# A change to a kernel

A Trainium2 kernel in raw Bass. Each change is traced through the code before it is run; then its result is given, and at the end why.

## The inputs

From the reference program:

~~~python
kernel_name = 'mk_adj_preln_d1_adj_r2_cb8bfc'
_drawn_inputs = setup_inputs
def setup_inputs(seed: int=0):
    np.random.seed(seed)
    _w = jnp.asarray
    def _rec_inputs():
        import jax
        import jax.numpy as jnp
        _gk = jax.random.key(seed)
        x = -0.0002928 + 1 * jax.random.normal(jax.random.fold_in(_gk, 1), (4096, 256), jnp.float32)
        _a = jax.random.bernoulli(jax.random.fold_in(_gk, 2), 0.000976562, (4096, 4096))
        adj = _a.astype(jnp.int32)
        return (x, adj)
    x, adj = _rec_inputs()
    def _L0_gnn_setup():
        import jax, jax.numpy as jnp
        import numpy as np
        N_X, N_NEIGH, D_IN, D_HID, D_OUT = (4096, 4096, 256, 32, 128)
        NEG_BIG = -9000000000000000.0
        key = jax.random.key(seed)
        ks = jax.random.split(key, 16)
        s_in = 1.0 / np.sqrt(D_IN)
        s_hid = 1.0 / np.sqrt(D_HID)
        return {'x': jax.random.normal(ks[0], (N_X, D_IN), jnp.float32), 'neigh': jax.random.normal(ks[1], (N_NEIGH, D_IN), jnp.float32), 'adj': jax.random.randint(ks[2], (N_X, N_NEIGH), 0, 2, jnp.int32), 'Wx1': jax.random.uniform(ks[3], (D_IN, D_HID), jnp.float32, -s_in, s_in), 'bx1': jnp.zeros((D_HID,), jnp.float32), 'Wx2': jax.random.uniform(ks[4], (D_HID, D_HID), jnp.float32, -s_hid, s_hid), 'bx2': jnp.zeros((D_HID,), jnp.float32), 'Wn1': jax.random.uniform(ks[5], (D_IN, D_HID), jnp.float32, -s_in, s_in), 'bn1': jnp.zeros((D_HID,), jnp.float32), 'Wn2': jax.random.uniform(ks[6], (D_HID, D_HID), jnp.float32, -s_hid, s_hid), 'bn2': jnp.zeros((D_HID,), jnp.float32), 'Wv': jax.random.uniform(ks[7], (D_IN, D_OUT), jnp.float32, -s_in, s_in), 'bv': jnp.zeros((D_OUT,), jnp.float32), 'Wfx': jax.random.uniform(ks[8], (D_IN, D_OUT), jnp.float32, -s_in, s_in), 'bfx': jnp.zeros((D_OUT,), jnp.float32)}
    _L0_gnn_all = _L0_gnn_setup()
    _L0_gnn_in = {k: v for k, v in _L0_gnn_all.items() if k in ('neigh', 'Wx1', 'bx1', 'Wx2', 'bx2', 'Wn1', 'bn1', 'Wn2', 'bn2', 'Wv', 'bv', 'Wfx', 'bfx')}
    del _L0_gnn_all
    return {'x': x, 'adj': adj, 'L0_gnn_neigh': _L0_gnn_in['neigh'], 'L0_gnn_Wx1': _L0_gnn_in['Wx1'], 'L0_gnn_bx1': _L0_gnn_in['bx1'], 'L0_gnn_Wx2': _L0_gnn_in['Wx2'], 'L0_gnn_bx2': _L0_gnn_in['bx2'], 'L0_gnn_Wn1': _L0_gnn_in['Wn1'], 'L0_gnn_bn1': _L0_gnn_in['bn1'], 'L0_gnn_Wn2': _L0_gnn_in['Wn2'], 'L0_gnn_bn2': _L0_gnn_in['bn2'], 'L0_gnn_Wv': _L0_gnn_in['Wv'], 'L0_gnn_bv': _L0_gnn_in['bv'], 'L0_gnn_Wfx': _L0_gnn_in['Wfx'], 'L0_gnn_bfx': _L0_gnn_in['bfx']}
def setup_inputs(seed=0):
    import zlib
    import numpy as np
    out = dict(_drawn_inputs(seed))
    spreads = {'L0_gnn_bx1': (0.0, 2.0),
     'L0_gnn_bx2': (0.0, 0.585),
     'L0_gnn_bn1': (0.0, 2.0),
     'L0_gnn_bn2': (0.0, 2.0),
     'L0_gnn_bv': (0.0, 0.1),
     'L0_gnn_bfx': (0.0, 0.1)}
    factors = {'L0_gnn_Wx1': 8.0, 'L0_gnn_Wx2': 8.0, 'L0_gnn_Wn1': 8.0, 'L0_gnn_Wn2': 8.0}
    for name, (base, spread) in spreads.items():
        noise = np.random.default_rng([zlib.crc32(name.encode()), seed]).standard_normal(out[name].shape)
        drawn = base * np.exp(spread * noise) if base else spread * noise
        out[name] = jnp.asarray(drawn.astype(out[name].dtype))
    for name, factor in factors.items():
        out[name] = (out[name] * factor).astype(out[name].dtype)
    return out
~~~

## The kernel

This version passes the check below. Parts that the changes do not touch are left out, as marked.

~~~python
import concourse.bass as bass
from concourse import mybir
from contextlib import ExitStack
def preln_gnn(nc, x, adj, neighT, wide, hidden, out):
    f32, bf16, f16, i32, u32 = (mybir.dt.float32, mybir.dt.bfloat16, mybir.dt.float16, mybir.dt.int32,
                                mybir.dt.uint32)
    ALU = mybir.AluOpType
    ACT = mybir.ActivationFunctionType
    AX = mybir.AxisListType
    P = 128
    N, D = x.shape
    M = adj.shape[1]
    KD = D // P
    R = 4
    G = N // (P * R)
    NT = N // P
    GW = P * R
    H = hidden.shape[0]
    DO = D // 2
    TW = DO + H
    MC = M // P
    Q = M // 512
    BIG = float(2 ** 100)
    EPS = 1e-5
    CELL = 512
    NK = M // CELL
    SEG = 4
    NC = SEG * 8
    NCAND = 3 * NC
    RANKS = 16
    J = 3
    X = RANKS - J
    CH = 2
    E = R * CH
    EXPBITS = 0x7F800000
    ROWBASE = (127 + 9) * 512
    NONE = 8192
    PKX, PKS, PKR, PKQ = 0, X, X + 1, X + 2
    PKW = X + 2 + H
# ... lines 40 to 43 left out
    PARTS = [[(0, R // 2), (R // 2, R)]] * G
    ROOTS = [(0, 1), (1, 3), (3, 5), (5, 7), (7, 8)]
    ROOTS_BY = [next(n for n, (g0, g1) in enumerate(ROOTS) if g0 <= g < g1) + 1 for g in range(G)]
    PARTS_BY = [sum(len(PARTS[i]) for i in range(g + 1)) for g in range(G)]
    ctx = ExitStack()
    with ctx:
        def sb(name, shape, dt=f32):
            return ctx.enter_context(nc.sbuf_tensor(name, shape, dt))
        def sem(name):
            return ctx.enter_context(nc.semaphore(name))
        table = nc.dram_tensor("table", (M + 1, TW), f32).ap()
# ... lines 55 to 59 left out
        before = sb("before", [P, P], bf16)
# ... lines 61 to 98 left out
        NA = 3
        NB = 3
# ... lines 101 to 137 left out
        NCB = 3
# ... lines 139 to 141 left out
        prod = wide_all[:, 0:R * J * H].rearrange("p (r j h) -> p r j h", r=R, j=J)
        prodx = sb("prodx", [P, E, H])
        rawscore = sb("rawscore", [P, R, J])
# ... lines 145 to 158 left out
        flag = sb("flag", [1, 1], i32)
        spare = colsall[:].rearrange("p b r j w -> p (b r j w)")
        d_adjt = [adjt[b][:] for b in range(2)]
        L = adjt[2][:].bitcast(f32)
        naT = bitsall[:, 1:NB, :].rearrange("p b m -> p (b m)").bitcast(f32)[0:H + 1, :]
        masked = bits[0]
        V = spare[:, 0:MC * DO].rearrange("p (c d) -> p c d", d=DO)
        na = spare[:, MC * DO:MC * TW].rearrange("p (c h) -> p c h", h=H)
        negpart = [spare[:, MC * TW + 512 * k:MC * TW + 512 * (k + 1)] for k in range(2)]
        PT = [spare[:, MC * TW + 512 * (2 + k):MC * TW + 512 * (3 + k)] for k in range(2)]
        d_q = hgrp[:].rearrange("p r d -> p (r d)")[:, 0:R * (H + 1)].rearrange("p (r h) -> p r h", r=R)
        xag = rowsT[0][0:H + 1, 0, :]
        TAIL = MC * TW + 512 * 4
# ... lines 172 to 178 left out
        psS = [ctx.enter_context(nc.psum_tensor(f"psS{b}", [P, 512], f32)) for b in range(2)]
        psT2 = ctx.enter_context(nc.psum_tensor("psT2", [P, 1024], f32))
        psT = [psT2[:, 512 * k:512 * (k + 1)] for k in range(KD)]
        psW = ctx.enter_context(nc.psum_tensor("psW", [P, 1024], f32))
        psE = ctx.enter_context(nc.psum_tensor("psE", [P, 512], f32))
        psO = ctx.enter_context(nc.psum_tensor("psO", [P, 512], f32))
# ... lines 185 to 195 left out
        psCheck = psE[:, 380:381]
# ... lines 197 to 200 left out
        NNW, NXW = 1, 3
# ... lines 202 to 249 left out
        start_made = sem("start_made")
        start_copied = sem("start_copied")
        ends_ready = sem("ends_ready")
        passed_ready = sem("passed_ready")
        pick_ready = sem("pick_ready")
        picked = sem("picked")
        got_ready = sem("got_ready")
        slot_ready = sem("slot_ready")
        slotx_ready = sem("slotx_ready")
        xsum_ready = sem("xsum_ready")
        xindex_ready = sem("xindex_ready")
        pickT_ready = sem("pickT_ready")
        away_from = sem("away_from")
        gathered = [sem(f"gathered{b}") for b in range(NCB)]
        xgathered = [sem(f"xgathered{b}") for b in range(NCB)]
        prod_ready = sem("prod_ready")
        prodx_ready = sem("prodx_ready")
        raw_ready = sem("raw_ready")
        xscore_ready = sem("xscore_ready")
        spread_ready = sem("spread_ready")
        spread_made = sem("spread_made")
        score_ready = sem("score_ready")
        leak_ready = sem("leak_ready")
        masked_ready = sem("masked_ready")
        smax_ready = sem("smax_ready")
        shifted = sem("shifted")
        exp_ready = sem("exp_ready")
        zsum_ready = sem("zsum_ready")
        zinv_ready = sem("zinv_ready")
        pnorm_ready = sem("pnorm_ready")
        back_made = sem("back_made")
# ... lines 281 to 287 left out
        check_step = sem("check_step")
        check_sum = sem("check_sum")
        flag_ready = sem("flag_ready")
        d_table = sem("d_table")
        d_naT = sem("d_naT")
# ... lines 293 to 312 left out
        NPC = 11
        def tiles(g):
            return slice(R * g, R * (g + 1))
        def groups(g0, g1):
            return slice(R * g0, R * g1)
        def exists(g):
            return 0 <= g < G
        block = ctx.enter_context(nc.Block())
        @block.sync
        def _(sp):
            def load_adj(t):
                if t >= NA:
                    sp.wait_ge(adj_read, t - NA + 1)
                sp.dma_start(adjt[t % NA][:], adj_v[t // R, :, t % R, :]).then_inc(adj_loaded[t % NA], 16)
            def load_x(g):
                sp.dma_start(xall[:, tiles(g), :], x_v[g]).then_inc(x_loaded[g], 16)
# ... lines 329 to 331 left out
            def store(g):
                sp.wait_ge(result_ready, g + 1)
                sp.dma_start(out_v[g], xall[:, tiles(g), :]).then_inc(out_stored, 16)
# ... lines 335 to 342 left out
            for t in range(NA + 1, NT):
# ... lines 344 to 346 left out
                if t % R == 1 and t >= 2 * R and t // R + 3 < G:
                    load_x(t // R + 3)
                if t >= 17 and t % R == 1:
                    store((t - 17) // R)
            for g in range(R, G):
                store(g)
            sp.wait_ge(flag_ready, 1)
            incomplete = sp.value_load(flag[0:1, 0:1], min_val=0, max_val=1)
            with sp.If(incomplete != 0):
                sp.dma_start(V, tab_r[:, :, 0:DO]).then_inc(d_table, 16)
# ... lines 357 to 359 left out
                def dense_loads(g, last):
                    sp.wait_ge(d_right, R * g + 1)
                    sp.dma_start(xres, x_v[g, :, :, DO:D]).then_inc(d_xres, 16)
                    for r in range(2, R):
                        sp.wait_ge(d_mask, R * g + r - 1)
                        sp.dma_start(d_adjt[r % 2], adj_v[g, :, r, :]).then_inc(d_adj[r % 2], 16)
                    for r in range(0 if last else 2):
                        sp.wait_ge(d_mask, R * g + r + 3)
                        sp.dma_start(d_adjt[r], adj_v[g + 1, :, r, :]).then_inc(d_adj[r], 16)
# ... lines 369 to 373 left out
        def _(pool):
            nfilled = [0]
            def fill(t, v):
                nc.gpsimd.memset(t, v).then_inc(filled, 1)
                nfilled[0] += 1
            def select(m, op, fill_, base, mult=1, step=-1, n=P):
                pool.wait_ge(filled, nfilled[0])
                nc.gpsimd.affine_select(out=m, in_=m, compare_op=op, fill=fill_, base=base,
                                        pattern=[[step, n]], channel_multiplier=mult).then_inc(filled, 1)
                nfilled[0] += 1
            def count_up(t, n, base, mult=0, step=1):
                nc.gpsimd.iota(t, pattern=[[step, n]], base=base, channel_multiplier=mult,
                               allow_small_or_imprecise_dtypes=True).then_inc(consts_ready, 1)
            def add_values(j):
                pool.wait_ge(tab_ready, j + 1)
                pool.wait_ge(vsum_added, j)
                nc.gpsimd.tensor_tensor(vsum, vsum, tab[j][:, :, 0:DO], ALU.add).then_inc(vsum_added, 1)
            def roots(n):
                g0, g1 = ROOTS[n]
                ts = groups(g0, g1)
                pool.wait_ge(var_ready, R * g1)
                nc.gpsimd.tensor_scalar(vareps[:, ts], meanvar[:, ts, 1], EPS, None, ALU.add).then_inc(vareps_ready, 1)
                pool.wait_ge(vareps_ready, n + 1)
                nc.gpsimd.tensor_tensor(rstd[:, ts], vareps[:, ts], halfneg[:, 0:R * (g1 - g0)], ALU.pow).then_inc(rstd_ready, 1)
            def gather(g):
                b = g % NCB
                def own(r):
                    for j in range(J):
                        nc.gpsimd.indirect_dma_start(cols[b][:, r, j, :], None, table[:, :],
                                                     bass.IndirectOffsetOnAxis(ap=index[g % 2][:, r, j:j + 1], axis=0),
                                                     bounds_check=bound, oob_is_err=False).then_inc(gathered[b], 16)
                def others():
                    pool.wait_ge(xindex_ready, g + 1)
                    for e in range(E):
                        nc.gpsimd.indirect_dma_start(cols[b][:, e // CH, J + e % CH, :], None, table[:, :],
                                                     bass.IndirectOffsetOnAxis(ap=xindex[:, e:e + 1], axis=0),
                                                     bounds_check=bound, oob_is_err=False).then_inc(xgathered[b], 16)
                if g >= NCB:
                    pool.wait_ge(mixed, g - NCB + 1)
                for i, (r0, r1) in enumerate(PARTS[g]):
                    if i == 1 and g in (0, 1, 3, 5):
                        roots((0, 1, 3, 5).index(g) + 1)
                    pool.wait_ge(index_ready, PARTS_BY[g] - len(PARTS[g]) + i + 1)
                    for r in range(r0, r1):
                        if r == 2 and g == G - 1:
                            others()
                        own(r)
                if g < G - 1:
                    others()
            fill(ident[:], 0.0)
            select(ident[:], ALU.not_equal, 1.0, 0)
            fill(vsum, 0.0)
            fill(identb[:], 0.0)
            fill(before[:], 1.0)
            fill(nowhere[:], float(2 ** 20))
            fill(unused[:], -BIG)
            select(identb[:], ALU.not_equal, 1.0, 0)
            select(before[:], ALU.is_ge, 0.0, -1, -1, 1)
            count_up(colcode[:], CELL, 0)
            count_up(colno[:], CH * P, 0)
            count_up(rowno[:], P, 1)
            count_up(colid[:], 1, 0, 1)
            nc.gpsimd.iota(negslot[:], pattern=[[P, CH], [-1, X]], base=0, channel_multiplier=0,
                           allow_small_or_imprecise_dtypes=True).then_inc(consts_ready, 1)
            pool.wait_ge(filled, nfilled[0])
            nc.gpsimd.memset(nowhere[:, 0:1], float(M + 257)).then_inc(consts_ready, 1)
            nc.gpsimd.memset(unused[:, 0:1], 0.0).then_inc(consts_ready, 1)
# ... lines 441 to 446 left out
            for j in range(G):
                add_values(j)
                if j == 5:
                    roots(0)
            pool.wait_ge(vmean_copied, 1)
            nc.gpsimd.dma_start(table[M:M + 1, :], vmean[:]).then_inc(mean_stored, 16)
            for j in range(G):
                pool.wait_ge(table_stored[j], 16)
            pool.wait_ge(mean_stored, 16)
            pool.wait_ge(consts_ready, NPC + 1)
            pool.wait_ge(wide_made, G)
            bound = pool.to_reg(M)
            for g in range(G):
                gather(g)
        @block.tensor
        def _(pe):
            def turn_x(g):
                pe.wait_ge(h_ready, R * (g + 1))
                if g == 0:
                    pe.wait_ge(filled, 2)
                    pe.wait_ge(tab_ready, G)
                if g > 0:
                    pe.wait_ge(T_copied, g)
                    pe.wait_ge(txT_copied, g)
                    pe.wait_ge(q_ready, g)
                for k in range(KD):
                    for r in range(R):
                        last = nc.tensor.transpose(psT[k][:, r * P:(r + 1) * P], hgrp[:, r, k * P:(k + 1) * P], ident[:])
                last.then_inc(turned, 1)
            def wide_n(j):
                pe.wait_ge(n_loaded[j], 16)
                if j >= 2:
                    pe.wait_ge(tab_ready, j - 1)
                for r in range(R):
                    for k in range(KD):
                        o = 512 * (r // 2) + TW * (r % 2)
                        last = nc.tensor.matmul(psN[j % 2][:, o:o + TW], staged[:, j, k, r * P:(r + 1) * P],
                                                wide_w["n"][:, k, :], start=k == 0, stop=k == KD - 1)
                last.then_inc(wide_made, 1)
            def wide_x(g):
                pe.wait_ge(T_copied, g + 1)
                if g == 0:
                    pe.wait_ge(tab_ready, G)
                    pe.wait_ge(bias_ready, 10)
                else:
                    pe.wait_ge(tanh_x, g)
                for r in range(R):
                    o = 512 * (r // 2) + TW * (r % 2)
                    if r % 2 == 0:
                        nc.tensor.matmul(psW[:, o:o + 2 * TW], onesb[:], bias_rows[:].rearrange("p b w -> p (b w)"),
                                         start=True, stop=False)
                    for k in range(KD):
                        last = nc.tensor.matmul(psW[:, o:o + TW], rowsT[g % 2][:, k, r * P:(r + 1) * P],
                                                wide_w["x"][:, k, :], start=False, stop=r % 2 == 1 and k == KD - 1)
                last.then_inc(wide_made, 1)
            def turn_tx(g):
                pe.wait_ge(tanh_x, g + 1)
                nc.tensor.transpose(psTx, tx[:], ident[:]).then_inc(tx_turned, 1)
            def make_q(g):
                pe.wait_ge(txT_copied, g + 1)
                nc.tensor.matmul(psQ, onesrow, qb[:].rearrange("p r h -> p (r h)"), start=True, stop=False)
                nc.tensor.matmul(psQ, txT[:], qw[:].rearrange("p r h -> p (r h)"), start=False,
                                 stop=True).then_inc(q_made, 1)
            def prepare():
                nc.tensor.matmul(psPrep, w2xT, w2nT, start=True, stop=True).then_inc(qw_made, 1)
            def prepare_bias():
                pe.wait_ge(qw_ready, 1 + R)
                nc.tensor.matmul(psPrep[0:1, :], b2x, w2nT, start=True, stop=True).then_inc(qw_made, 1)
            def search(t):
                b, c = t % 2, t % NB
                pe.wait_ge(adj_read, t + 1)
                if t >= 2:
                    pe.wait_ge(cells_kept, SEG * (t - 1))
                nc.tensor.matmul(psS[b][:], ones16[:], colcode[:], start=True, stop=False)
                for k in range(NK):
                    last = nc.tensor.matmul(psS[b][:], bitdiag[:, k, :], bits[c][:, k * CELL:(k + 1) * CELL],
                                            start=False, stop=k == NK - 1)
                last.then_inc(searched, 1)
            def place_extra(g):
                pe.wait_ge(extra_ready, PARTS_BY[g])
                if g > 0:
                    pe.wait_ge(got_ready, g)
                else:
                    pe.wait_ge(vmean_copied, 1)
                    pe.wait_ge(qw_ready, 2 + R)
                nc.tensor.matmul(psStart, before[:], extra[:], start=True, stop=True).then_inc(start_made, 1)
            def pick_extra(g):
                pe.wait_ge(pick_ready, R * (g + 1))
                pe.wait_ge(start_copied, g + 1)
                pe.wait_ge(ends_ready, g + 1)
                pe.wait_ge(pkx_ready, PARTS_BY[g])
                pe.wait_ge(q_ready, g + 1)
                for e in range(E):
                    r, c = e // CH, e % CH
                    last = nc.tensor.matmul(psPick[:, e, :], pick[g % 2][:, r, c * P:(c + 1) * P], pk[:, R * g + r, 0:PKW],
                                            start=True, stop=True)
                last.then_inc(picked, 1)
            def spread_scores(g):
                pe.wait_ge(spread_ready, g + 1)
                pe.wait_ge(pickT_ready, g + 1)
                if g > 0:
                    pe.wait_ge(result_ready, g)
                for e in range(E):
                    last = nc.tensor.matmul(psSpread[:, e // CH, :], pickT[g % 2][:, e, :], spread[:, e, :],
                                            start=e % CH == 0, stop=e % CH == CH - 1)
                last.then_inc(spread_made, 1)
            def give_back(g):
                pe.wait_ge(pnorm_ready, g + 1)
                for e in range(E):
                    r, c = e // CH, e % CH
                    last = nc.tensor.matmul(psBack[:, e, :], pick[g % 2][:, r, c * P:(c + 1) * P], pnorm[:, r, J:RANKS],
                                            start=True, stop=True)
                last.then_inc(back_made, 1)
            def mix(g):
                b = g % NCB
                pe.wait_ge(xweighted, g + 1)
                pe.wait_ge(backx_ready, g + 1)
                for e in range(E):
                    r, c = e // CH, e % CH
                    last = nc.tensor.matmul(psMix[:, r, :], pickT[g % 2][:, e, :], cols[b][:, r, J + c, 0:DO],
                                            start=c == 0, stop=c == CH - 1)
                last.then_inc(mixed, 1)
            def check():
                pe.wait_ge(check_step, 6)
                nc.tensor.matmul(psCheck, onesf[:], badsum[:], start=True, stop=True).then_inc(check_sum, 1)
            def keep_warm(n):
                pe.wait_ge(cells_kept, SEG * NT)
                for k in range(n):
                    nc.tensor.matmul(psS[0][:], bitdiag[:, k % NK, :], bits[(NT - 1) % NB][:, 0:CELL], start=True, stop=True)
# ... lines 576 to 587 left out
            last.then_inc(mean_made, 1)
            prepare_bias()
            turn_x(0)
            search(1)
            wide_x(0)
            search(2)
            turn_tx(0)
            make_q(0)
            search(3)
            place_extra(0)
            search(R)
            pick_extra(0)
            turn_x(1)
            for i in range(-1, G):
                f = i + 2
                if i >= 0 and exists(i + 1):
                    place_extra(i + 1)
                if exists(f):
                    search(R * f + 1)
                if i >= 0 and exists(i + 1):
                    pick_extra(i + 1)
                if exists(i):
                    spread_scores(i)
                if i == G - 1:
                    check()
                    keep_warm(10)
                    pe.wait_ge(prod_ready, G)
                    keep_warm(8)
                if exists(f):
                    search(R * f + 2)
                    wide_x(f)
                if exists(i):
                    give_back(i)
                if i == G - 1:
                    keep_warm(6)
                if exists(f):
                    search(R * f + 3)
                if exists(i):
                    mix(i)
                if exists(f):
                    turn_tx(f)
                    make_q(f)
                if exists(f + 1):
                    search(R * (f + 1))
                    turn_x(f + 1)
            pe.wait_ge(flag_ready, 1)
            incomplete = pe.value_load(flag[0:1, 0:1], min_val=0, max_val=1)
            with pe.If(incomplete != 0):
                pe.wait_ge(result_ready, G)
# ... lines 637 to 644 left out
                with pe.Fori(0, G) as g:
                    pe.wait_ge(d_qcopied, g + 1)
                    pe.sem_inc(pe_gate, 1)
                    for r in range(R):
                        last = nc.tensor.transpose(dbank[5][0:H + 1, r * P:(r + 1) * P], d_q[:, r, :], ident[:])
                    last.then_inc(d_qturned, 1)
                    pe.wait_ge(d_xag, g + 1)
                    for r in range(R):
# ... lines 653 to 659 left out
                        def weights_T(u):
                            pe.wait_ge(d_pt[u % 2], (Q // 2) * t + u // 2 + 1)
                            for c in range(4):
                                last = nc.tensor.transpose(dbank[2 + u % 2][:, c * P:(c + 1) * P],
                                                           L[:, (4 * u + c) * P:(4 * u + c + 1) * P], ident[:])
                            last.then_inc(d_xpose, 1)
# ... lines 666 to 668 left out
                        for u in range(Q):
# ... lines 670 to 672 left out
                            for c in range(4):
                                last = nc.tensor.matmul(dbank[4][:, 0:DO], PT[u % 2][:, c * P:(c + 1) * P], V[:, 4 * u + c, :],
                                                        start=(u == 0 and c == 0), stop=(u == Q - 1 and c == 3))
                        last.then_inc(d_agg, 1)
        @block.scalar
        def _(act):
# ... lines 679 to 683 left out
            def read_adj(t):
                act.wait_ge(adj_loaded[t % NA], 16 * (t // NA + 1))
                if t >= NB:
                    act.wait_ge(searched, t - NB + 1)
                if t == NB - 1:
                    act.wait_ge(vsum_added, 6)
                    for j in range(3, 6):
                        act.wait_ge(table_stored[j], 16)
                nc.scalar.activation(bits[t % NB], adjt[t % NA][:], ACT.Relu,
                                     accum_out=adjsum[:, t:t + 1]).then_inc(adj_read, 1)
            def copy_T(g):
                act.wait_ge(turned, g + 1)
                if g >= 2:
                    act.wait_ge(wide_made, G + g - 1)
                else:
                    act.wait_ge(vsum_added, g + 2)
                    act.wait_ge(table_stored[g + 1], 16)
                nc.scalar.activation(rowsT[g % 2][:].rearrange("p k w -> p (k w)"), psT2[:], ACT.Copy).then_inc(T_copied, 1)
            def tanh_rows(j):
                act.wait_ge(tab_ready, j + 1)
                nc.scalar.activation(tab[j][:, :, DO:TW], tab[j][:, :, DO:TW], ACT.Tanh).then_inc(tanh_n, 1)
                act.wait_ge(tanh_n, j + 1)
                act.dma_start(tab_w[j], tab[j]).then_inc(table_stored[j], 16)
            def normalise(g):
                act.wait_ge(shift_ready, g + 1)
                act.wait_ge(x_loaded[g], 16)
                if g > 0:
                    act.wait_ge(turned, g)
                else:
                    act.wait_ge(vsum_added, 1)
                    act.wait_ge(table_stored[0], 16)
                for r in range(R):
                    t = R * g + r
                    nc.scalar.activation(hgrp[:, r, :], xall[:, t, :], ACT.Relu, scale=rstd[:, t:t + 1],
                                         bias=shift[:, t:t + 1]).then_inc(h_ready, 1)
            def tanh_hid(g):
                act.wait_ge(left_ready, g + 1)
                if g > 0:
                    act.wait_ge(tx_turned, g)
                nc.scalar.activation(tx[:].rearrange("p (a c h) -> p a c h", a=2, c=2), psW_v[:, :, :, DO:TW],
                                     ACT.Tanh).then_inc(tanh_x, 1)
            def copy_txT(g):
                act.wait_ge(tx_turned, g + 1)
                if g > 0:
                    act.wait_ge(q_made, g)
                nc.scalar.activation(txT[:], psTx, ACT.Copy).then_inc(txT_copied, 1)
            def keep_picked(g):
                act.wait_ge(picked, g + 1)
                if g >= 2:
                    act.wait_ge(prodx_ready, g - 1)
                nc.scalar.activation(got[g % 2][:], psPick, ACT.Copy).then_inc(got_ready, 1)
            def extra_rows(g):
                b = g % 2
                act.wait_ge(got_ready, g + 1)
                if g >= 2:
                    act.wait_ge(mixed, g - 1)
                if g == 1:
                    for j in (6, 7):
                        act.wait_ge(table_stored[j], 16)
                for e in range(E):
                    nc.scalar.activation(pickT[b][:, e, :], rowno[:], ACT.Square, bias=got[b][:, e, PKR:PKR + 1]).then_inc(away_from, 1)
                act.wait_ge(away_from, E * (g + 1))
                nc.scalar.activation(pickT[b], pickT[b], ACT.Relu, bias=1.0, scale=-1.0).then_inc(pickT_ready, 1)
            def exponentials(g):
                act.wait_ge(shifted, g + 1)
                nc.scalar.activation(prob[:], masked_s[:], ACT.Exp).then_inc(exp_ready, 1)
# ... lines 750 to 764 left out
            for i in range(-1, G):
# ... lines 766 to 783 left out
                if exists(f + 1):
                    read_adj(R * (f + 1) + 1)
            act.wait_ge(flag_ready, 1)
            incomplete = act.value_load(flag[0:1, 0:1], min_val=0, max_val=1)
            with act.If(incomplete != 0):
# ... lines 789 to 814 left out
        def _(dve):
            def table_rows(j):
                dve.wait_ge(wide_made, j + 1)
                if j == 0:
                    dve.wait_ge(n_weights_loaded, 16 * NNW)
                nc.vector.tensor_tensor(tab[j].rearrange("p (a c) w -> p a c w", a=2), psN_v[j % 2],
                                        bias_n.unsqueeze(1).unsqueeze(1).to_broadcast([P, 2, 2, TW]),
                                        ALU.add).then_inc(tab_ready, 1)
            def moments(g):
                dve.wait_ge(x_loaded[g], 16)
                if g > 0:
                    dve.wait_ge(var_ready, R * g)
                for r in range(R):
                    nc.vector.bn_stats(stats[:, r, :], xall[:, R * g + r, :]).then_inc(stats_ready, 1)
                dve.wait_ge(stats_ready, R * (g + 1))
                for r in range(R):
                    nc.vector.bn_aggr(meanvar[:, R * g + r, :], stats[:, r, :]).then_inc(var_ready, 1)
            def shifts(g):
                dve.wait_ge(rstd_ready, ROOTS_BY[g])
                dve.wait_ge(var_ready, R * (g + 1))
                nc.vector.scalar_tensor_tensor(shift[:, tiles(g)], meanvar[:, tiles(g), 0], -1.0, rstd[:, tiles(g)],
                                               ALU.mult, ALU.mult).then_inc(shift_ready, 1)
            def left_half(g):
                dve.wait_ge(wide_made, G + g + 1)
                dve.wait_ge(h_ready, R * (g + 1))
                xl = xall[:, tiles(g), 0:DO].rearrange("p (a c) w -> p a c w", a=2)
                nc.vector.tensor_tensor(xl, psW_v[:, :, :, 0:DO], xl, ALU.add).then_inc(left_ready, 1)
            def keep_q(g):
                dve.wait_ge(q_made, g + 1)
                nc.vector.tensor_copy(pk[:, tiles(g), PKQ:PKW + 1], psQ.rearrange("p (r h) -> p r h", r=R)).then_inc(q_ready, 1)
            def cells(t):
                g, r = t // R, t % R
                dve.wait_ge(searched, t + 1)
                if g > 0 and r == 0:
                    dve.wait_ge(replaced, R * g)
                for s in range(SEG):
                    w = CELL // SEG
                    nc.vector.max(cand[:, r, 8 * s:8 * s + 8], psS[t % 2][:, s * w:(s + 1) * w]).then_inc(cells_kept, 1)
            def rank(g, part):
# ... lines 854 to 859 left out
                for k in range(2):
                    have = cand[:, r0:r1, k * NC:(k + 1) * NC]
                    if k:
                        dve.wait_ge(rest_ready, 2 * q + k)
                    nc.vector.tensor_scalar(topbits[:, r0:r1], have.bitcast(i32), EXPBITS, None, ALU.bitwise_and).then_inc(bits_split, 1)
                    dve.wait_ge(bits_split, 2 * q + k + 1)
                    nc.vector.tensor_tensor(cand[:, r0:r1, (k + 1) * NC:(k + 2) * NC], have, topbits[:, r0:r1].bitcast(f32),
# ... lines 867 to 876 left out
            def decode(g, part):
# ... lines 878 to 884 left out
                if q > 0:
                    dve.wait_ge(pkx_ready, q)
                nc.vector.tensor_scalar(codebits[:, rs], cb, EXPBITS, None, ALU.bitwise_and).then_inc(code_split, 1)
                nc.vector.tensor_scalar(codeband[:, rs], cb, 23, 9, ALU.logical_shift_right, ALU.logical_shift_left).then_inc(code_split, 1)
                nc.vector.tensor_scalar(taken[:, rs], cd, float(CELL), None, ALU.is_ge).then_inc(taken_ready, 1)
                dve.wait_ge(code_split, 3 * q + 1)
                nc.vector.tensor_tensor(codelow[:, rs], cd, codebits[:, rs].bitcast(f32), ALU.subtract).then_inc(code_split, 1)
# ... lines 892 to 895 left out
                dve.wait_ge(code_split, 3 * q + 3)
                nc.vector.tensor_scalar(coden[:, rs], codelow[:, rs], CELL - 1, None, ALU.bitwise_and).then_inc(coden_ready, 1)
                dve.wait_ge(taken_ready, q + 1)
                nc.vector.tensor_reduce(count[:, ts], taken[:, rs], AX.X, ALU.add).then_inc(counted, 1)
                dve.wait_ge(coden_ready, q + 1)
                nc.vector.scalar_tensor_tensor(place[:, rs], codeband[:, rs], float(-ROWBASE), coden[:, rs], ALU.add, ALU.add).then_inc(place_ready, 1)
                dve.wait_ge(counted, q + 1)
                nc.vector.tensor_scalar(extra[:, rs], count[:, ts], float(-J), 0.0, ALU.add, ALU.max).then_inc(extra_ready, 1)
                dve.wait_ge(place_ready, q + 1)
                dve.wait_ge(away_ready, q + 1)
                nc.vector.tensor_tensor(index[b][:, rs], place[:, rs], away[:, rs], ALU.add).then_inc(index_ready, 1)
                nc.vector.tensor_scalar(pk[:, ts, PKX:PKX + X], place[:, rs, J:RANKS], -1.0, float(NONE), ALU.mult,
                                        ALU.add).then_inc(pkx_ready, 1)
            def extra_places(g):
                b = g % 2
                dve.wait_ge(start_made, g + 1)
                nc.vector.tensor_copy(pk[:, tiles(g), PKS], psStart).then_inc(start_copied, 1)
                nc.vector.tensor_tensor(ends[:, tiles(g)], psStart, extra[:], ALU.add).then_inc(ends_ready, 1)
                dve.wait_ge(ends_ready, g + 1)
                if g > 0:
                    dve.wait_ge(pick_ready, R * g)
                for r in range(R):
                    nc.vector.tensor_scalar(passed[:, r, :], colno[:], ends[:, R * g + r:R * g + r + 1], None,
                                            ALU.is_ge).then_inc(passed_ready, 1)
                for r in range(R):
# ... lines 921 to 923 left out
            def extra_index(g):
# ... lines 925 to 931 left out
                                               ALU.subtract, ALU.is_equal).then_inc(slot_ready, 1)
                dve.wait_ge(slot_ready, g + 1)
                nc.vector.tensor_tensor(slotx[:], slot[b][:], got[b][:, :, PKX:PKX + X], ALU.mult).then_inc(slotx_ready, 1)
                dve.wait_ge(slotx_ready, g + 1)
                nc.vector.tensor_reduce(xsum[:], slotx[:], AX.X, ALU.add).then_inc(xsum_ready, 1)
                dve.wait_ge(xsum_ready, g + 1)
                nc.vector.tensor_scalar(xindex[:], xsum[:], -1.0, float(NONE), ALU.mult, ALU.add).then_inc(xindex_ready, 1)
            def own_products(g):
                b = g % NCB
                dve.wait_ge(gathered[b], 16 * R * J * (g // NCB + 1))
                nc.vector.tensor_tensor(prod, cols[b][:, :, 0:J, DO:TW],
                                        pk[:, tiles(g), PKQ:PKW].unsqueeze(2).to_broadcast([P, R, J, H]),
                                        ALU.mult).then_inc(prod_ready, 1)
            def own_scores(g):
                b = g % NCB
                if g < G - 1:
                    own_products(g)
                dve.wait_ge(xgathered[b], 16 * E * (g // NCB + 1))
                nc.vector.tensor_tensor(prodx[:].rearrange("p (r c) h -> p r c h", c=CH), cols[b][:, :, J:J + CH, DO:TW],
                                        got[g % 2][:, :, PKQ:PKW].rearrange("p (r c) h -> p r c h", c=CH),
                                        ALU.mult).then_inc(prodx_ready, 1)
                def sum_own():
                    dve.wait_ge(prod_ready, g + 1)
                    nc.vector.tensor_reduce(rawscore[:], prod, AX.X, ALU.add).then_inc(raw_ready, 1)
                if g < G - 1:
                    sum_own()
                dve.wait_ge(prodx_ready, g + 1)
                nc.vector.tensor_reduce(xscore[:], prodx[:], AX.X, ALU.add).then_inc(xscore_ready, 1)
                dve.wait_ge(xscore_ready, g + 1)
                nc.vector.tensor_tensor(spread[:], slot[g % 2][:], xscore[:].unsqueeze(2).to_broadcast([P, E, X]),
                                        ALU.mult).then_inc(spread_ready, 1)
                if g == G - 1:
                    dve.wait_ge(check_sum, 1)
                    nc.vector.tensor_scalar(flag[:], psCheck[0:1, :], 0.0, None, ALU.is_gt).then_inc(flag_ready, 1)
                    own_products(g)
                    sum_own()
                dve.wait_ge(raw_ready, g + 1)
                nc.vector.tensor_tensor(score[:, :, 0:J], rawscore[:], pk[:, tiles(g), PKW:PKW + 1].to_broadcast([P, R, J]),
                                        ALU.add).then_inc(score_ready, 1)
            def softmax_in(g):
                dve.wait_ge(spread_made, g + 1)
                nc.vector.tensor_tensor(score[:, :, J:RANKS], psSpread, pk[:, tiles(g), PKW:PKW + 1].to_broadcast([P, R, X]),
                                        ALU.add).then_inc(score_ready, 1)
                dve.wait_ge(score_ready, 2 * g + 2)
                nc.vector.scalar_tensor_tensor(leak[:], score[:], 0.01, score[:], ALU.mult, ALU.max).then_inc(leak_ready, 1)
                dve.wait_ge(leak_ready, g + 1)
                nc.vector.tensor_tensor(leak[:], leak[:], unmask[g % 2][:], ALU.add).then_inc(masked_ready, 1)
                dve.wait_ge(masked_ready, g + 1)
                nc.vector.tensor_reduce(smax[:], leak[:], AX.X, ALU.max).then_inc(smax_ready, 1)
                dve.wait_ge(smax_ready, g + 1)
                nc.vector.tensor_tensor(masked_s[:], leak[:], smax[:].unsqueeze(2).to_broadcast([P, R, RANKS]),
                                        ALU.subtract).then_inc(shifted, 1)
            def softmax_out(g):
                dve.wait_ge(exp_ready, g + 1)
                nc.vector.tensor_reduce(zsum[:], prob[:], AX.X, ALU.add).then_inc(zsum_ready, 1)
                dve.wait_ge(zsum_ready, g + 1)
                nc.vector.reciprocal(zinv[:], zsum[:]).then_inc(zinv_ready, 1)
                dve.wait_ge(zinv_ready, g + 1)
                nc.vector.tensor_tensor(pnorm[:], prob[:], zinv[:].unsqueeze(2).to_broadcast([P, R, RANKS]),
                                        ALU.mult).then_inc(pnorm_ready, 1)
            def own_sum(g, js):
                b = g % NCB
                dve.wait_ge(pnorm_ready, g + 1)
                dve.wait_ge(h_ready, R * (g + 1))
                for j in js:
                    for r in range(R):
                        if j > 0:
                            dve.wait_ge(own_added, R * (J * g + j - 1) + r + 1)
                        xr = xall[:, R * g + r, DO:D]
                        nc.vector.scalar_tensor_tensor(xr, cols[b][:, r, j, 0:DO], pnorm[:, r, j:j + 1], xr,
                                                       ALU.mult, ALU.add).then_inc(own_added, 1)
            def weigh_extra(g):
                b = g % NCB
                dve.wait_ge(back_made, g + 1)
                nc.vector.tensor_tensor(backx[:], psBack, slot[g % 2][:], ALU.mult).then_inc(backx_ready, 1)
                dve.wait_ge(backx_ready, g + 1)
                nc.vector.tensor_reduce(xprob[:], backx[:], AX.X, ALU.add).then_inc(xprob_ready, 1)
                dve.wait_ge(xprob_ready, g + 1)
                theirs = cols[b][:, :, J:J + CH, 0:DO]
                nc.vector.tensor_tensor(theirs, theirs, xprob[:].rearrange("p (r c) -> p r c", c=CH).unsqueeze(3).to_broadcast([P, R, CH, DO]),
                                        ALU.mult).then_inc(xweighted, 1)
            def result(g):
                dve.wait_ge(mixed, g + 1)
                xr = xall[:, tiles(g), DO:D]
                dve.wait_ge(own_added, R * J * (g + 1))
                nc.vector.tensor_tensor(xr, psMix, xr, ALU.add).then_inc(result_ready, 1)
            def prepare():
                dve.wait_ge(qw_made, 1)
                dve.wait_ge(qw_ready, 1)
                for r in range(R):
                    nc.vector.tensor_copy(qw[r * H:(r + 1) * H, r, :], psPrep[r * H:(r + 1) * H, 0:H + 1]).then_inc(qw_ready, 1)
            def prepare_bias():
                dve.wait_ge(qw_made, 2)
                nc.vector.tensor_copy(qb[:], psPrep[0:1, 0:H + 1].unsqueeze(1).to_broadcast([1, R, H + 1])).then_inc(qw_ready, 1)
# ... lines 1026 to 1044 left out
            for k in range(NK):
                nc.vector.tensor_scalar(bitdiag[:, k, :], ident[:], float(CELL * 2 ** k), None,
                                        ALU.mult).then_inc(bitdiag_ready, 1)
            nc.vector.memset(onesb[:], 1.0).then_inc(bias_ready, 1)
# ... lines 1049 to 1074 left out
            for i in range(-1, G):
# ... lines 1076 to 1089 left out
                    softmax_out(i)
                if exists(i):
                    own_sum(i, range(J if i < G - 1 else J - 1))
                if exists(i + 3):
                    shifts(i + 3)
                if exists(f):
                    if len(PARTS[f]) > 1:
                        rank(f, 0)
                        decode(f, 0)
                    left_half(f)
                    cells(R * f + 2)
                if exists(i):
                    weigh_extra(i)
                if i == G - 1:
                    own_sum(i, [J - 1])
                if i == -1:
                    moments(3)
                if exists(i + 5):
                    moments(i + 5)
                if exists(f):
                    cells(R * f + 3)
                if exists(i):
                    result(i)
                if exists(f):
                    rank(f, len(PARTS[f]) - 1)
                    keep_q(f)
                    decode(f, len(PARTS[f]) - 1)
                if i == G - 2:
                    dve.wait_ge(adj_read, NT)
                    nc.vector.tensor_tensor(bad[:, 0, :], adjsum[:], count[:], ALU.not_equal).then_inc(check_step, 1)
                    nc.vector.tensor_scalar(bad[:, 1, :], ends[:], float(CH * P), None, ALU.is_gt).then_inc(check_step, 1)
                    dve.wait_ge(check_step, 4)
                    nc.vector.tensor_reduce(badsum[:], bad[:], AX.XY, ALU.add).then_inc(check_step, 2)
            dve.wait_ge(flag_ready, 1)
            incomplete = dve.value_load(flag[0:1, 0:1], min_val=0, max_val=1)
            with dve.If(incomplete != 0):
                dve.sem_inc(d_leaky, 2)
                dve.sem_inc(d_pt[1], 1)
                dve.sem_inc(d_right, 1)
                dve.sem_inc(d_rinv, 1)
                nc.vector.memset(naT[H:H + 1, :], 1.0).then_inc(d_naT_copied, 1)
                for q in range(Q):
                    dve.wait_ge(d_naT, q + 1)
                    nc.vector.tensor_copy(naT[0:H, q * 512:(q + 1) * 512], dbank[q % 2][0:H, :]).then_inc(d_naT_copied, 1)
                with dve.Fori(0, G) as g:
                    for r in range(R):
# ... lines 1136 to 1138 left out
                        for q in range(Q):
                            dve.wait_ge(d_neg, Q * t + q + 1)
                            dve.sem_inc(dve_gate, 1)
                            nc.vector.tensor_tensor_reduce(out=L[:, q * 512:(q + 1) * 512], in0=dbank[q % 2],
                                                           in1=negpart[q % 2], scale=1.0, scalar=-3.0e38,
                                                           op0=ALU.add, op1=ALU.max,
                                                           accum_out=cmax[:, q:q + 1]).then_inc(d_leaky, 1)
                        dve.wait_ge(d_leaky, Q * (t + 1) + 2)
                        nc.vector.tensor_reduce(rmax[:], cmax[:], AX.X, ALU.max).then_inc(d_rmax, 1)
                        dve.wait_ge(d_rmax, t + 1)
                        nc.vector.tensor_scalar(nmax[:], rmax[:], -1.0, None, ALU.mult).then_inc(d_nmax, 1)
                        for u in range(1, Q, 2):
                            dve.wait_ge(d_xpose, Q * t + u + 1)
# ... lines 1152 to 1159 left out
                        nc.vector.scalar_tensor_tensor(right[:, r, :], dbank[4][:, 0:DO], rinv[:], xres[:, r, :],
                                                       ALU.mult, ALU.add).then_inc(d_right, 1)
_WEIGHTS = ["Wx1", "bx1", "Wx2", "bx2", "Wn1", "bn1", "Wn2", "bn2", "Wv", "bv", "Wfx", "bfx"]
def kernel(**inputs):
# ... lines 1164 to 1170 left out
    P, R = 128, 4
    M, D = neigh.shape
    H = Wx1.shape[1]
    neighT = neigh.reshape(M // (P * R), P, R, D // P, P).transpose(0, 4, 3, 2, 1).reshape(M // (P * R), P, D // P, P * R)
    def by_rows(w):
        return w.reshape(D // P, P, -1).transpose(1, 0, 2).reshape(P, -1)
    width = (2 * D // P + 1) * (D // 2 + H)
    wide = np.zeros((P + 1, width), x.dtype)
    wide[:P] = np.concatenate([by_rows(np.concatenate([Wv, Wn1], 1)), np.tile(np.concatenate([bv, bn1]), (P, 1)),
                               by_rows(np.concatenate([Wfx, Wx1], 1))], 1)
    wide[P, :D // 2 + H] = np.concatenate([bfx, bx1])
    hidden = np.concatenate([np.tile(Wx2.T, (1, R)), Wn2.T, bn2[:, None], bx2[:, None]], 1)
    for name, a in (("x", x), ("adj", adj), ("neighT", neighT), ("wide", wide), ("hidden", hidden)):
        a = np.ascontiguousarray(a)
        arrays[name] = a
        args.append(nc.dram_tensor(name, a.shape, mybir.dt.from_np(a.dtype), kind="ExternalInput").ap())
    args.append(nc.dram_tensor("out", arrays["x"].shape, mybir.dt.float32, kind="ExternalOutput").ap())
# ... lines 1188 to 1190 left out
~~~

## The check

Each version is built for the chip and then run in the instruction-level simulator with its race detector on. The run must end, and the outputs must be finite and agree with the reference within bounds. A version can fail by a data race, a semaphore race, a deadlock, NaN or inf, wrong values, a read of memory that it has not written, or a refusal by the build. The simulator fills memory that was never written with NaN and refuses most reads of bytes that still belong to an earlier tile.

## Change 1, to the kernel above

~~~diff
--- before.py
+++ after.py
@@ -415,11 +415,8 @@
                         roots((0, 1, 3, 5).index(g) + 1)
                     pool.wait_ge(index_ready, PARTS_BY[g] - len(PARTS[g]) + i + 1)
                     for r in range(r0, r1):
-                        if r == 2 and g == G - 1:
-                            others()
                         own(r)
-                if g < G - 1:
-                    others()
+                others()
             fill(ident[:], 0.0)
             select(ident[:], ALU.not_equal, 1.0, 0)
             fill(vsum, 0.0)
@@ -600,25 +597,31 @@
             turn_x(1)
             for i in range(-1, G):
                 f = i + 2
+                if i == G - 2:
+                    keep_warm(8)
                 if i >= 0 and exists(i + 1):
                     place_extra(i + 1)
+                if i == G - 2:
+                    keep_warm(7)
                 if exists(f):
                     search(R * f + 1)
                 if i >= 0 and exists(i + 1):
                     pick_extra(i + 1)
+                if i == G - 1:
+                    pe.wait_ge(xgathered[i % NCB], 16 * E * (i // NCB + 1) - 48)
+                    keep_warm(12)
                 if exists(i):
                     spread_scores(i)
                 if i == G - 1:
                     check()
-                    keep_warm(10)
-                    pe.wait_ge(prod_ready, G)
-                    keep_warm(8)
+                if i >= G - 2:
+                    keep_warm(7)
                 if exists(f):
                     search(R * f + 2)
                     wide_x(f)
                 if exists(i):
                     give_back(i)
-                if i == G - 1:
+                if i >= G - 2:
                     keep_warm(6)
                 if exists(f):
                     search(R * f + 3)
@@ -944,27 +947,18 @@
                                         ALU.mult).then_inc(prod_ready, 1)
             def own_scores(g):
                 b = g % NCB
-                if g < G - 1:
-                    own_products(g)
+                own_products(g)
                 dve.wait_ge(xgathered[b], 16 * E * (g // NCB + 1))
                 nc.vector.tensor_tensor(prodx[:].rearrange("p (r c) h -> p r c h", c=CH), cols[b][:, :, J:J + CH, DO:TW],
                                         got[g % 2][:, :, PKQ:PKW].rearrange("p (r c) h -> p r c h", c=CH),
                                         ALU.mult).then_inc(prodx_ready, 1)
-                def sum_own():
-                    dve.wait_ge(prod_ready, g + 1)
-                    nc.vector.tensor_reduce(rawscore[:], prod, AX.X, ALU.add).then_inc(raw_ready, 1)
-                if g < G - 1:
-                    sum_own()
+                dve.wait_ge(prod_ready, g + 1)
+                nc.vector.tensor_reduce(rawscore[:], prod, AX.X, ALU.add).then_inc(raw_ready, 1)
                 dve.wait_ge(prodx_ready, g + 1)
                 nc.vector.tensor_reduce(xscore[:], prodx[:], AX.X, ALU.add).then_inc(xscore_ready, 1)
                 dve.wait_ge(xscore_ready, g + 1)
                 nc.vector.tensor_tensor(spread[:], slot[g % 2][:], xscore[:].unsqueeze(2).to_broadcast([P, E, X]),
                                         ALU.mult).then_inc(spread_ready, 1)
-                if g == G - 1:
-                    dve.wait_ge(check_sum, 1)
-                    nc.vector.tensor_scalar(flag[:], psCheck[0:1, :], 0.0, None, ALU.is_gt).then_inc(flag_ready, 1)
-                    own_products(g)
-                    sum_own()
                 dve.wait_ge(raw_ready, g + 1)
                 nc.vector.tensor_tensor(score[:, :, 0:J], rawscore[:], pk[:, tiles(g), PKW:PKW + 1].to_broadcast([P, R, J]),
                                         ALU.add).then_inc(score_ready, 1)
@@ -1102,6 +1096,8 @@
                     weigh_extra(i)
                 if i == G - 1:
                     own_sum(i, [J - 1])
+                    dve.wait_ge(check_sum, 1)
+                    nc.vector.tensor_scalar(flag[:], psCheck[0:1, :], 0.0, None, ALU.is_gt).then_inc(flag_ready, 1)
                 if i == -1:
                     moments(3)
                 if exists(i + 5):
~~~

### Trace

1. The hunks, in diff order.
- Pool `gather(g)`: `others()` for g = G-1 moves from before `own(2)` to after `own(3)`. It touches `xindex`, `cols[1]`, `xgathered[1]` and `gathered[1]`.
- PE loop: `keep_warm(8)` and `keep_warm(7)` are added at i = 6 around `place_extra(7)`. At i = 7 a wait on `xgathered[i % NCB]` with `- 48` and `keep_warm(12)` are added. `keep_warm(10)`, the `prod_ready` wait and `keep_warm(8)` go. `keep_warm(7)` and `keep_warm(6)` now run for i >= 6. They touch `psS[0]`, `bitdiag` and `bits[1]`.
- DVE `own_scores`: the last group follows the ordinary order, and the `flag` block leaves it. It touches `prod`, `rawscore`, `psCheck` and `flag`.
- DVE loop: the `flag` block lands after `own_sum(i, [J - 1])` at i = 7.

2. Pool order. G = 4096/512 = 8, so the last group is g = 7, b = 7 % 3 = 1. Before, parts were (0,2) and (2,4), with `others()` at r = 2. Now twelve own gathers are issued, then `wait_ge(xindex_ready, 8)`, then E = 8 extra gathers. Could an own gather now be missing a wait it needs? Each part still has its `index_ready` wait, and buffer reuse is still covered by `pool.wait_ge(mixed, g - NCB + 1)`, that is 5. `mixed` at 5 means group 4, the previous user of `cols[1]`, has been mixed. The own columns of group 4 were read by `own_sum`, which precedes `weigh_extra(4)` on the DVE; `weigh_extra` has waits on later DVE work before `xweighted`, and `mix(4)` waits for that. This is the same guard as for the other groups. Closed by the `mixed` wait.

3. Does the pool order deadlock? `index_ready` for the second part of group 7 comes from `decode(7, 1)` at DVE i = 5. `xindex_ready` 8 needs `got_ready` 8, hence `pick_extra(7)` in PE i = 6. The call site of `extra_index` is left out, but the old schedule also needed xindex 8 before `own_scores(7)` could pass, and nothing in PE i = 7 could come first, since `spread_scores(7)` waits `spread_ready` 8. No cycle appears.

4. `keep_warm` at i = 6. It waits `cells_kept >= SEG * NT` = 4*32 = 128. The last increments come from `cells(31)` at DVE i = 5 (f = 7). PE has issued `search(31)` at i = 5 already. DVE before `cells(31)` needs `back_made` 6, which `give_back(5)` supplies before `search(31)`. So the wait ends. Does a matmul into `psS[0]` meet a DVE read? `cells(30)` was the last reader of `psS[0]`, and 128 covers it. `bits[(32-1) % 3]` = `bits[1]` was written by `read_adj(31)`, ordered by `adj_read` before `search(31)`. It has no later writer in the main path.

5. Could the dense path overwrite `bits[1]` (as `naT`) during a warm matmul? The DVE memset of `naT[H:H + 1, :]` follows `result(7)`, which waits `mixed` 8. `mix(7)` is issued after every `keep_warm`, and the Trainium skill's TensorE page states that matmuls complete in program order. Closed by `dve.wait_ge(mixed, g + 1)`.

6. Last group in `own_scores`. `own_products(7)` waits `gathered[1] >= 16*12*3` = 576, the full total. It writes `prod`, whose previous reader is the reduce of group 6; that reduce incremented `raw_ready` to 7 and the DVE waited for it. `rawscore` was last read by the score add of group 6, covered by `score_ready >= 14` in `softmax_in(6)`. The reduce now waits `prod_ready` 8 after the prodx multiply. All operands are unchanged in space and type.

7. Removed PE wait `prod_ready, G`. Did it protect anything? After it came only warm matmuls and `give_back(7)`, which has its own `pnorm_ready` 8. That implies the products. Nothing rests on it.

8. The flag block. `check_sum` comes from PE `check()` after `spread_scores(7)`; it waits `check_step` 6 = 1 + 1 + 2 from i = 6, plus two increments elsewhere in left-out setup code or paths, unchanged. At the new place the DVE has already waited `back_made` 8, later than `check()` in PE order. No deadlock.

9. Does the `psCheck` read meet a PE write to its bank? `psCheck = psE[:, 380:381]`. At that time PE may run `mix(7)`, since `xweighted` is already incremented. The line that binds `psMix` is left out. Its shape is R*DO = 4*128 = 512 columns, a whole bank. `psPick` has 8 * 47 = 376 columns and `psStart` 4, which fits 380 as the next free column of `psE`. `spread_scores` waiting `result_ready` and `mix` waiting `backx_ready` fit spread, back and mix sharing another bank. So the printed evidence puts mix outside `psE`; this gives no conflict. ACT's last read of `psPick` precedes `pickT_ready` 8, hence precedes `check()`.

10. Flag consumers: SP, PE, ACT and DVE all wait `flag_ready` 1. It is incremented once. The load on DVE follows its explicit wait. The later time only delays them.

11. The added PE wait. At i = 7: `xgathered[1] >= 16 * 8 * (7 // 3 + 1) - 48` = 384 - 48 = 336. Groups 1 and 4 contribute 128 each, 256 in all, and both are finished: `own_scores(4)` waited 256, and group 7 waits on `mixed` 5. The remaining 80 must come from group 7's eight gathers, each adding 16, all issued back to back without waits between them. Which five meet it? Nothing in `others()` fixes that: the loop only issues. The Trainium skill's DMA page says that completions on the SDMA engines are not ordered between DMAs, and that an intermediate value of a shared semaphore does not identify which DMA has landed.

12. Does that harm any data? The following `keep_warm(12)` reads only `bitdiag` and `bits[1]`. `mix(7)` reads `cols[1]` after `xweighted` 8, which follows the DVE's full 384 wait. So values stay right. The wait itself, however, can be met by different subsets of eight unordered increments.

13. Is any DMA wait of the printed passing code of this kind? `n_weights_loaded` waits 16*NNW, `gathered` 192 per use, `xgathered` 128 per use, and `x_loaded[g]`, `n_loaded[j]`, `table_stored[j]` are one semaphore per transfer. Every visible DMA wait asks for the full total in flight. The engine counts that are waited partly, such as `filled` 2, come from an in-order engine. The 336 wait is the sole partial one among DMA increments.

14. Weighing. Order, buffers, banks and liveness close, and the numbers should match. The one fault is `pe.wait_ge(xgathered[i % NCB], 16 * E * (i // NCB + 1) - 48)`, present on every schedule and met at PE i = 7. The forecast is a semaphore race. What remains uncertain is whether the detector treats gathers of one queue as ordered in their increments, in which case the version would pass.

Verdict before the run: it fails with a semaphore race (chance of passing: 33 in 100).

### Result

The version failed with a semaphore race.

~~~text
SemaphoreRace: PE (I-1546) waits for semaphore $190 xgathered1 >= 336, which can be met by Pool (I-492) (incremented it to 272), Pool (I-493) (incremented it to 288), Pool (I-494) (incremented it to 304), Pool (I-495) (incremented it to 320), Pool (I-496) (incremented it to 336) and also by Pool (I-495) (incremented it to 320), Pool (I-496) (incremented it to 336), Pool (I-497) (incremented it to 352), Pool (I-498) (incremented it to 368), Pool (I-499) (incremented it to 384): on hardware the wait may pass after either.
~~~

## Trying a fix

Step 11 found it: I-492 to I-499 are the eight extra gathers of group 7, raising `xgathered1` from 256 to 384. The wait of I-1546 for 336 counts any five. It must count all eight: the `- 48` goes, the wait and `keep_warm(12)` stay.

~~~diff
--- before.py
+++ after.py
@@ -609,5 +609,5 @@
                     pick_extra(i + 1)
                 if i == G - 1:
-                    pe.wait_ge(xgathered[i % NCB], 16 * E * (i // NCB + 1) - 48)
+                    pe.wait_ge(xgathered[i % NCB], 16 * E * (i // NCB + 1))
                     keep_warm(12)
                 if exists(i):
~~~

At i = 7 the wait asks for 16 * 8 * 3 = 384, every increment `xgathered[1]` ever gets, so no other subset can meet it. No cycle arises: `spread_scores(7)` already needs `spread_ready` 8, which follows the DVE's own wait for 384. The warm matmuls touch nothing the gathers write. What remains is a fault that the first message hid, in the moved flag block or in left-out bank bindings. Chance of passing: 91 in 100.

The patched version passed the check.

The run confirms that a wait for all 384 passes the check together with the rest of the change; the patched version was not run on a chip. The patch cures the fault: no other set of increments meets that count. It gives up the overlap of `keep_warm(12)` with gathers still in flight, as these matmuls now start once every extra row has landed. No hunk was tested alone.

## Why change 1 failed

The deciding rule: on a semaphore raised by several DMAs in flight, an increment that a wait does not count is safe only when it is ordered after the wait or after the increments that it counted. The gathers left over were ordered after neither; the Trainium skill's DMA page states that nothing orders DMAs across the 16 engines. Before the change PE paced itself by `prod_ready`, raised once per group by the DVE in order.

On a chip the early wait could pass after varying sets, but only `keep_warm(12)` moves with it. By the code only the checker objects. Chip behaviour: not run.

The trace in hindsight. The forecast was right, and by the real cause. Step 11 decided it, and step 12 correctly found that no data depends on the wait. Step 7 is wrong in one detail: `mix(7)` also came after the removed wait, but its own waits for `xweighted` 8 and `backx_ready` 8 follow `pnorm_ready` 8 on the DVE, so the conclusion of the step holds. Step 3 rests on the left-out call site of `extra_index`, step 8 on two left-out `check_step` increments, and step 9 guesses the bank of `psMix` from column counts.

The result settles the doubt in step 14: the checker does not treat gathers issued in order on one queue as ordered in their increments. The patched version keeps the moved flag block, the new `keep_warm` calls and the reordered gathers, so the check accepts those together; the bank of `psMix` is still not printed.

To carry over. When a change adds a wait on a semaphore raised by several DMAs in flight, compare its value with the full total that can have arrived by then. A partial count is safe only if the increments left out are ordered after the wait or after the counted ones. Otherwise different subsets can meet it, and the check fails the version even when the wait only paces warm-up matmuls and guards no data.
